# A change to a kernel

A Trainium2 kernel in raw Bass. Each change is traced through the code before it is run; then its result is given, and at the end why.

## The inputs

From the reference program:

~~~python
kernel_name = 'mk_audio_tower_d1_tok_aud1d768_r4_af593a'
~~~

The reference program's inputs, by name, type and shape:

~~~text
x: float32 [4, 120000]
L0_tok_cw0: float32 [128, 1, 10]
L0_tok_cb0: float32 [128]
L0_tok_gw0: float32 [128]
L0_tok_gb0: float32 [128]
L0_tok_cw1: float32 [128, 128, 3]
L0_tok_cb1: float32 [128]
L0_tok_gw1: float32 [128]
L0_tok_gb1: float32 [128]
L0_tok_cw2: float32 [128, 128, 3]
L0_tok_cb2: float32 [128]
L0_tok_gw2: float32 [128]
L0_tok_gb2: float32 [128]
L0_tok_cw3: float32 [128, 128, 3]
L0_tok_cb3: float32 [128]
L0_tok_gw3: float32 [128]
L0_tok_gb3: float32 [128]
L0_tok_cw4: float32 [128, 128, 3]
L0_tok_cb4: float32 [128]
L0_tok_gw4: float32 [128]
L0_tok_gb4: float32 [128]
L0_tok_cw5: float32 [128, 128, 2]
L0_tok_cb5: float32 [128]
L0_tok_gw5: float32 [128]
L0_tok_gb5: float32 [128]
L0_tok_pw: float32 [192, 128]
L0_tok_pb: float32 [192]
L0_attn_W_Q: float32 [12, 192, 64]
L0_attn_b_Q: float32 [12, 64]
L0_attn_W_K: float32 [12, 192, 64]
L0_attn_b_K: float32 [12, 64]
L0_attn_W_V: float32 [12, 192, 64]
L0_attn_b_V: float32 [12, 64]
L0_attn_W_O: float32 [12, 64, 192]
L0_attn_b_O: float32 [192]
L0_ffn_gate_w: float32 [192, 8]
L0_ffn_gate_b: float32 [8]
L0_ffn_w1: float32 [8, 192, 768]
L0_ffn_b1: float32 [8, 768]
L0_ffn_w2: float32 [8, 768, 192]
L0_ffn_b2: float32 [8, 192]
~~~

## The kernel

This version passes the check below. Parts that the changes do not touch are left out, as marked.

~~~python
from contextlib import ExitStack
import numpy as np
import concourse.bass as bass
from concourse import mybir
BATCH, SAMPLES = 4, 120000
COLS, PITCH = 125, 126
ROWS = [192, 96, 48, 24, 12, 6]
CONV_LAYERS, CH, GROUP = 6, 128, 4
TAPS0, STRIDE0 = 10, 5
PER_COL = SAMPLES // COLS
SUB, NBLK = 6, 32
WIN = STRIDE0 * (SUB - 1) + TAPS0
WSCALE = 64.0
BLK_STEP = SUB * STRIDE0
D, HEADS, DH, EXPERTS, FF = 192, 12, 64, 8, 768
D1 = D - 128
HALF = D // 2
CHUNKS = FF // 128
PAIRS = HEADS // 2
TOK = ROWS[5] * COLS
SEQ = TOK - 1
# ... lines 22 to 26 left out
SLOT_TILES = (BATCH * SEQ + EXPERTS * 127) // 128
# ... lines 28 to 34 left out
EARLY_COLS = -(-256 // ROWS[5])
# ... lines 36 to 125 left out
    return sum(engine in job[2] for job in JOBS[phase])
# ... lines 127 to 169 left out
def at(sem, phase, k, b=None, pr=None):
    setup, *each = COUNTS[sem]
    tower, pair, last_pair, post = each
# ... lines 173 to 202 left out
    return sum(engine in job[2] for job in JOBS[phase][:n + 1])
def norm_chunk_of(layer, row):
    before = sum(len(NORM_CHUNKS[i]) for i in range(1, layer))
    edge = 0
    for n, rows in enumerate(NORM_CHUNKS[layer]):
# ... lines 208 to 220 left out
def audio_tower(nc, ins, out):
    fp32, fp16, bf16, i32 = mybir.dt.float32, mybir.dt.float16, mybir.dt.bfloat16, mybir.dt.int32
# ... lines 223 to 225 left out
    with ctx:
        def sb(name, shape, dt=fp32):
            return ctx.enter_context(nc.sbuf_tensor(name, shape, dt))
        def sem(name):
            return ctx.enter_context(nc.semaphore(name))
        ident = sb("ident", [128, 128])
# ... lines 232 to 244 left out
        wscale_col = sb("wscale_col", [128, 1])
# ... lines 246 to 261 left out
        before = sb("before", [128, 128])
# ... lines 263 to 309 left out
        for l, first in enumerate((0, 0, H0, 0, H0)):
            both = rows_at(first, l).bitcast(fp16)
# ... lines 312 to 323 left out
        xt_parts = take(3 * TOK // 2).bitcast(fp16).rearrange("p (a t) -> p a t", a=3)
# ... lines 325 to 333 left out
        q_parts = take(TOK).bitcast(fp16).rearrange("p (a t) -> p a t", a=2)
        k_parts = take(TOK).bitcast(fp16).rearrange("p (a t) -> p a t", a=2)
        q_stack = take(TOK).bitcast(fp16).rearrange("p (h t) -> p h t", h=2)
        k_stack = take(2 * TOK).bitcast(fp16).rearrange("p (h a t) -> p h a t", h=2, a=2)
# ... lines 338 to 343 left out
        cwn = [None] + [take((2 if l == 5 else 3) * CH) for l in range(1, CONV_LAYERS)]
        cw0pad = take(SUB * 3 * WIN // 2).bitcast(fp16).rearrange("p (m k) -> p m k", m=SUB)
        pwn = take(2 * CH).rearrange("p (a c) -> p a c", a=2)
        EARLY = (EXPERTS + 2) * FF + (EXPERTS + 1) * CHUNKS * D + 2 * D
        cursor[0] = ARENA - EARLY
# ... lines 349 to 357 stand in the diff
        counts = take(EXPERTS)
        ntiles = take(EXPERTS)
        tiles_end = take(EXPERTS)
        jump = take(EXPERTS)
        tile_f = take(32)
# ... lines 363 to 369 left out
        expert_of_tile = take(16).bitcast(fp16)
        xtile, rest, out_tile, out_row, hid, hid_parts, x_parts = [], [], [], [], [], [], []
        for _ in range(2):
            xtile.append(take(D))
            rest.append(take(D + 1))
            out_tile.append(take(D))
            out_row.append(take(1))
            hid.append(take(FF))
            hid_parts.append(take(FF).bitcast(fp16).rearrange("p (a c t) -> p a c t", a=2, c=CHUNKS))
            x_parts.append(take(256).bitcast(fp16).rearrange("p (a k t) -> p a k t", a=2, k=2))
        assert cursor[0] + EXPERTS * FF // 2 <= heads_first - TT * ROW
        cursor[0] = heads_first - TT * ROW - EXPERTS * FF // 2
        assert cursor[0] >= zt_first
        w1a_high = take(EXPERTS * FF // 2).bitcast(fp16).rearrange("p (e f) -> p e f", e=EXPERTS)
        cursor[0] = heads_first
        w1a_raw = take(EXPERTS * FF).rearrange("p (e f) -> p e f", e=EXPERTS)
        w1a_low = take(EXPERTS * FF // 2).bitcast(fp16).rearrange("p (e f) -> p e f", e=EXPERTS)
        assert cursor[0] <= ARENA - EARLY, cursor[0]
        ps = ctx.enter_context(nc.psum_tensor("ps", [128, 8 * 512], fp32))
        def slot(n):
# ... lines 390 to 395 stand in the diff
        params_loaded = sem("params_loaded")
        slots_cleared = sem("slots_cleared")
        pads_ready = sem("pads_ready")
        cw0_stacked = sem("cw0_stacked")
        q_bias_scaled = sem("q_bias_scaled")
        expert_loaded = [sem(f"expert_loaded_{e}") for e in range(EXPERTS)]
        w1a_loaded, b2_loaded = sem("w1a_loaded"), sem("b2_loaded")
        w2_step, w2_split, b2_split = sem("w2_step"), sem("w2_split"), sem("b2_split")
        w1a_made, w1a_split, w1b_made, w1b_split = (sem(f"w1{half}_{done}") for half in "ab" for done in ("made", "split"))
        moe_consts = sem("moe_consts")
        tiles_ready = sem("tiles_ready")
        xtile_loaded = [sem(f"xtile_loaded_{par}") for par in range(2)]
        rest_loaded = [sem(f"rest_loaded_{par}") for par in range(2)]
        scatter_begun = [sem(f"scatter_begun_{par}") for par in range(2)]
# ... lines 410 to 416 stand in the diff
        def wait(eng, name, phase, k, b=None, pr=None):
            assert at(name, phase, k, 0, 0) > 0, (name, phase, k)
            eng.wait_ge(S[name], at(name, phase, k, b, pr))
        def first_layer_rows(a, piece):
            j, i = piece // 3, piece % 3
            rows = a[:, 24 * j * PITCH:24 * (j + 1) * PITCH].rearrange("p (k m c) -> p m k c", m=SUB, c=PITCH)
            return rows[:, 2 * i:2 * i + 2, :, :]
        def split_views(layer, piece):
# ... lines 425 to 428 left out
            cut = slice(r * PITCH, (r + NORM_CHUNKS[layer][piece]) * PITCH)
# ... lines 430 to 432 left out
        def _(sp):
            def load(dst, src, loaded=params_loaded):
                sp.dma_start(dst, src, allow_slow_non_contiguous=True).then_inc(loaded, 16)
# ... lines 436 to 466 left out
            def stack_heads(phase, b, pr=None):
                for hh in range(2):
                    if hh == 1 and phase == PAIR:
                        wait(sp, "ps_full", phase, job_index(phase, "s", (STEPS - 1,)) + 1, b, pr)
                    rows = slice(DH * hh, DH * hh + DH)
                    halves = [slice(DH * part, DH * part + DH) for part in range(2)]
                    if hh == 0:
                        wait(sp, "q_split", phase, 1, b, pr)
# ... lines 475 to 477 left out
                    if hh == 0:
                        wait(sp, "parts_ready", phase, 1, b, pr)
                    for part in range(2):
                        sp.dma_start(k_stack[halves[part], hh, :, :], k_parts[rows, :, :]
                                     ).then_inc(S[f"head{hh}_stacked"], 16)
            load_pair(0)
            sp.wait_ge(pads_ready, 3)
            sp.dma_start(slot_dram[SPARE_ROW:SPARE_ROW + 128, :], empty_slot[:, :]).then_inc(slots_cleared, 16)
            sp.wait_ge(S["w_split"], 1)
            load_pair(1)
            with sp.Fori(0, BATCH - 1) as b:
                stack_heads(TOWER, b)
                wait(sp, "w_split", TOWER, 1, b)
                load_pair(2)
                with sp.Fori(0, PAIRS - 3) as pr:
                    stack_heads(PAIR, b, pr)
                    wait(sp, "w_split", PAIR, 1, b, pr)
                    load_pair(pr + 3)
                for pr in (PAIRS - 3, PAIRS - 2):
                    stack_heads(PAIR, b, pr)
                    wait(sp, "w_split", PAIR, 1, b, pr)
                    load_pair(pr + 3 - PAIRS)
            b = BATCH - 1
# ... lines 501 to 507 stand in the diff
            wait(sp, "w_split", TOWER, 1, b)
            load_pair(2)
            load_experts(range(0, 2))
            sp.dma_start(b2_raw[0:EXPERTS, :], ins["L0_ffn_b2"]).then_inc(b2_loaded, 16)
            for pr in range(PAIRS - 1):
                stack_heads(PAIR, b, pr)
                wait(sp, "w_split", PAIR, 1, b, pr)
                load_pair((pr + 3) % PAIRS)
                load_experts(range(2 + 2 * pr, min(4 + 2 * pr, EXPERTS)))
            wait(sp, "ps_full", LAST_PAIR, len(JOBS[LAST_PAIR]), b)
            sp.dma_start(w1a_raw[HALF:HALF + 1, :, :], ins["L0_ffn_b1"].unsqueeze(0)).then_inc(w1a_loaded, 16)
            for e in range(EXPERTS):
                sp.dma_start(w1a_raw[0:HALF, e, :], ins["L0_ffn_w1"][e, 0:HALF, :]).then_inc(w1a_loaded, 16)
            wait(sp, "ends_ready", MOE, 0)
            for e in range(EXPERTS):
                end = sp.value_load(ends[0:1, e:e + 1], min_val=REGION * e, max_val=REGION * e + BATCH * SEQ)
                sp.dma_start(slot_dram[bass.ds(end, 128), :], empty_slot[:, :]).then_inc(slots_cleared, 16)
            def row_of(j):
                tile = tile_row[0:1, j:j + 1] if isinstance(j, int) else tile_row[0:1, bass.ds(j, 1)]
                return sp.value_load(tile, min_val=0, max_val=SPARE_ROW)
            def load_x(i, par, first=False):
                j = i * 2 + par
                if not first:
                    sp.wait_ge(xt_full, j - 1)
                sp.dma_start(xtile[par], slot_dram[bass.ds(row_of(j), 128), 0:D]).then_inc(xtile_loaded[par], 16)
            def load_rest(i, par, first=False):
                j = i * 2 + par
                if not first:
                    sp.wait_ge(y_taken, j - 1)
                sp.dma_start(rest[par], slot_dram[bass.ds(row_of(j), 128), D:ROW]).then_inc(rest_loaded[par], 16)
            wait(sp, "scattered", MOE, 0)
            sp.wait_ge(slots_cleared, 16 * (EXPERTS + 1))
            sp.wait_ge(tiles_ready, 1)
# ... lines 541 to 554 left out
            sp.wait_ge(out_scattered[0], 16 * (SLOT_TILES // 2 + 1))
            sp.wait_ge(out_scattered[1], 16 * (SLOT_TILES // 2))
        @block.gpsimd
        def _(pool):
# ... lines 559 to 601 left out
            def load_samples(b):
                x = ins["x"][b:b + 1, :] if isinstance(b, int) else ins["x"][bass.ds(b, 1), :]
                rows = x.rearrange("a (p n) -> (a p) n", n=PER_COL)
                pool.dma_start(xa[0:COLS, 0:PER_COL], rows).then_inc(S["x_loaded"], 16)
                pool.dma_start(xa[0:COLS - 1, PER_COL:PER_COL + STRIDE0], rows[1:COLS, 0:STRIDE0]
                               ).then_inc(S["x_loaded"], 16)
            def split_weights(phase, b=None, pr=None):
# ... lines 609 to 611 left out
                times = wscale_col[:, :].unsqueeze(2).to_broadcast([128, 3, 128])
# ... lines 613 to 615 left out
                g.tensor_tensor(wqkv1[:, :, :], wqkv1[:, :, :], times, ALU.mult).then_inc(S["w_step"], 1)
# ... lines 617 to 623 left out
            def split_next(b, pr):
                wait(pool, "head1_stacked", PAIR, 0, b, pr)
                once = ones_col[:, :].to_broadcast([128, TOK])
                for kind, full, parts in (("q", q_full, q_parts), ("k", k_full, k_parts)):
                    wait(pool, "act_freed", PAIR, freed(PAIR, ACT_ENGINE, job_index(PAIR, kind, ())), b, pr)
                    g.tensor_tensor(parts[:, 0, :], full, once, ALU.mult).then_inc(S[f"{kind}_high"], 1)
# ... lines 630 to 632 left out
            g.tensor_tensor(carry[:, 1:2], ones_col[:, :], ones_col[:, :], ALU.mult).then_inc(S["rows_free"], 1)
# ... lines 634 to 638 left out
            def tower_and_first_weights(b):
# ... lines 640 to 644 left out
                for p in range(LN_PARTS):
                    two = slice(2 * p, 2 * p + 2)
# ... lines 647 to 650 left out
            def end_of_batch(b):
# ... lines 652 to 655 left out
                g.tensor_tensor(carry[:, 0:1], ones_col[:, :], ones_col[:, :], ALU.mult
                                ).then_inc(S["scatters_begun"], 1)
                for t in range(TT):
                    rows = SEQ - 128 * (TT - 1) if t == TT - 1 else 128
                    pool.indirect_dma_start(out=slot_dram,
                                            out_offset=bass.IndirectOffsetOnAxis(ap=slots[0:rows, t:t + 1], axis=0),
                                            in_=token_rows[0:rows, t, :], in_offset=None
                                            ).then_inc(S["scattered"], 16)
                wait(pool, "scattered", POST, 16 * TT, b)
# ... lines 665 to 677 stand in the diff
                tower_and_first_weights(b)
                with pool.Fori(0, PAIRS - 1) as pr:
                    split_next(b, pr)
                    split_weights(PAIR, b, pr)
                end_of_batch(b)
# ... lines 683 to 706 left out
            def scatter_out(i, par, first=False):
                j = i * 2 + par
                pool.wait_ge(y_taken, j + 1)
# ... lines 710 to 725 left out
        def _(act):
# ... lines 727 to 731 left out
            for g, n, kind, args in jobs_of(SETUP):
                wait(act, "ps_full", SETUP, n + 1)
                if kind == "cw0t":
                    src = bank(g, 0).bitcast(fp16)[0:3 * WIN, 0:SUB * CH].rearrange("p (m c) -> p m c", m=SUB)
                    a.activation(cw0f[:, :], bank(g, 1)[0:TAPS0, 0:CH], ACT.Copy)
                    a.activation(cw0t[:, :, :], src, ACT.Copy).then_inc(S["act_freed"], 1)
                elif kind == "pwt":
                    a.activation(pwt[:, :], bank(g, 0)[:, 0:D], ACT.Copy).then_inc(S["act_freed"], 1)
                else:
                    a.activation(spare[:, n + 10:n + 11], bank(g, 0)[:, 0:1], ACT.Copy).then_inc(S["act_freed"], 1)
            def normalise(layer, b):
                wait(act, "affine_ready", TOWER, layer, b)
                r = 0
                for rows in NORM_CHUNKS[layer]:
                    src = ys[layer][:, r * PITCH:(r + rows) * PITCH]
                    dst = src
                    if layer == 5:
# ... lines 749 to 753 left out
                        src, dst = all_rows[:, :, EARLY_COLS:COLS], tokens[:, :, EARLY_COLS:COLS]
# ... lines 755 to 757 left out
            def attention_job(phase, g, n, kind, args, b, pr=None):
# ... lines 759 to 770 left out
                if kind in ("q", "k"):
                    if phase == PAIR:
                        wait(act, "parts_ready", phase, 0, b, pr)
                    dst, w = (q_parts, 0) if kind == "q" else (k_parts, 1)
# ... lines 775 to 778 left out
                    if phase == TOWER:
                        a.activation(dst[:, 0, :].rearrange("p (k n) -> p k n", k=2), src, ACT.Identity, bias=bias,
                                     scale=unscale)
                    a.activation(full.rearrange("p (k n) -> p k n", k=2), src, ACT.Identity, bias=bias,
                                 scale=unscale).then_inc(S["act_freed"], 1)
# ... lines 784 to 798 left out
                else:
# ... lines 800 to 804 left out
                    a.activation(z[0:m, i, DH * hh:DH * hh + DH], slot(g)[0:m, Z_AT:Z_AT + DH], ACT.Copy,
                                 scale=rinv[0:m, k:k + 1]).then_inc(S["act_freed"], 1)
            act.wait_ge(params_loaded, 16 * n_dmas[params_loaded])
            act.wait_ge(q_bias_scaled, 1)
            with act.Fori(0, BATCH) as b:
                layer = 0
                for g, n, kind, args in jobs_of(TOWER):
                    if kind == "conv":
# ... lines 813 to 816 left out
                        rows = cut[0]
                        dst = ys[layer][:, r * PITCH:(r + sum(cut)) * PITCH]
                        src = slot(g).rearrange("p (k n) -> p k n", k=2)[:, 0:len(cut), 0:rows * PITCH]
                        a.activation(dst.rearrange("p (k n) -> p k n", k=len(cut)), src, ACT.Identity,
                                     scale=1.0 / WSCALE).then_inc(S["act_freed"], 1)
                    elif kind == "conv0":
# ... lines 823 to 832 left out
                        a.activation(stage[:, piece % STAGES, :].rearrange("p (m n) -> p m n", m=2), src,
                                     ACT.Gelu_apprx_tanh,
                                     bias=affine[:, 1:2], scale=affine[:, 0:1]).then_inc(S["act_freed"], 1)
                    elif kind in ("q", "k", "v", "s"):
                        attention_job(TOWER, g, n, kind, args, b)
                    else:
                        assert kind == "xtr"
                        if layer == 5:
                            normalise(5, b)
                            layer = None
                            for p in range(LN_PARTS):
                                wait(act, "ln_scaled", TOWER, p + 1, b)
                                for i in (2 * p, 2 * p + 1):
                                    m = tile_rows(i)
                                    last = a.activation(xn_hi[0:m, i, :], h[0:m, i, :], ACT.Identity,
                                                        bias=lnb[0:m, i:i + 1], scale=lnr[0:m, i:i + 1])
                                last.then_inc(S["xn_high"], 1)
                        wait(act, "ps_full", TOWER, n + 1, b)
                        a.activation(xt_parts[:, args[0], :], bank(g, 0).bitcast(fp16)[:, 0:TOK], ACT.Copy
                                     ).then_inc(S["act_freed"], 1)
                with act.Fori(0, PAIRS - 1) as pr:
# ... lines 854 to 857 left out
                for g, n, kind, args in jobs_of(POST):
                    wait(act, "ps_full", POST, n + 1, b)
                    a.activation(xnt1[0:D1, 0:TOK], slot(g)[0:D1, 0:TOK], ACT.Copy).then_inc(S["act_freed"], 1)
            act.wait_ge(w1a_loaded, 16 * (EXPERTS + 1))
            wait(act, "ps_full", POST, job_index(POST, "wo", (1,)) + 1, BATCH - 1)
            for e in range(EXPERTS):
                a.activation(w1a_high[0:HALF + 1, e, :], w1a_raw[0:HALF + 1, e, :], ACT.Copy, scale=WSCALE
                             ).then_inc(w1a_made, 1)
            for e in range(EXPERTS):
# ... lines 867 to 889 stand in the diff
            state = {"phase": SETUP, "n": 0, "b": None, "pr": None}
            def enter(phase, b=None, pr=None):
                state.update(phase=phase, n=0, b=b, pr=pr)
            def step(ins_):
                state["n"] += 1
# ... lines 895 to 912 left out
            step(v.tensor_scalar(cw0s[:, :], cw0n[:, :], WSCALE, None, ALU.mult))
# ... lines 914 to 923 left out
            for n, (kind, args, who) in enumerate(JOBS[SETUP]):
# ... lines 925 to 931 left out
                v.scalar_tensor_tensor(out=cwt[l][:, 1, :, :], in0=src, scalar=WSCALE, in1=cwt[l][:, 0, :, :],
                                       op0=ALU.mult, op1=ALU.subtract).then_inc(S["dve_freed"], 1)
            def group_stats(layer, pieces, b):
# ... lines 935 to 938 left out
                v.scalar_tensor_tensor(out=ms[:, 1:2], in0=ms[:, 0:1], scalar=ms[:, 0:1], in1=mv[:, 1:2],
                                       op0=ALU.mult, op1=ALU.add).then_inc(S["channel_stats"], 1)
            def group_affine(phase, layer, g, n, b=None):
# ... lines 942 to 951 left out
                scale = affine[:, 0:1] if layer else tmp[:, 0:1]
# ... lines 953 to 963 left out
            def token_vars(tiles):
# ... lines 965 to 971 left out
                v.tensor_scalar(lnv[:, some], lnmv[:, some, 1], EPS, None, ALU.add).then_inc(S["var_ready"], 1)
# ... lines 973 to 978 left out
            def final_layernorm(meanwhile):
# ... lines 980 to 985 left out
                v.tensor_scalar(lnv[:, :], lnmv[:, :, 1], EPS, None, ALU.add).then_inc(S["var_ready"], 1)
# ... lines 987 to 989 left out
            def scaled_part(p, b):
                two = slice(2 * p, 2 * p + 2)
                wait(dve, "rstd_ready", TOWER, CONV_LAYERS + p, b)
                v.scalar_tensor_tensor(out=lnb[:, two], in0=lnmv[:, two, 0], scalar=-1.0, in1=lnr[:, two],
                                       op0=ALU.mult, op1=ALU.mult).then_inc(S["ln_scaled"], 1)
# ... lines 995 to 1017 left out
            def halo(layer, b):
                r = ROWS[layer] * PITCH
                high, low = hs[layer]
                v.tensor_copy(high[:, r:r + PITCH], high[:, 1:1 + PITCH])
                v.tensor_copy(low[:, r:r + PITCH], low[:, 1:1 + PITCH]).then_inc(S["halo_done"], 1)
            def split(unit, b):
                src, high, low = split_views(*unit)
                n = SPLITS.index(unit) + 1
                v.tensor_copy(high, src).then_inc(S["hi_done"], 1)
                dve.wait_ge(S["hi_done"], at("hi_done", TOWER, n, b))
                v.tensor_tensor(low, src, high, ALU.subtract).then_inc(S["lo_done"], 1)
# ... lines 1029 to 1031 left out
            def attention_job(phase, n, kind, args, b, pr=None):
                g = slot_of(phase, n)
                wait(dve, "ps_full", phase, n + 1, b, pr)
                if kind in ("q", "k"):
                    wait(dve, "act_freed", phase, freed(phase, ACT_ENGINE, n), b, pr)
                    full, dst = (q_full, q_parts) if kind == "q" else (k_full, k_parts)
# ... lines 1038 to 1054 left out
                else:
                    assert kind == "zt"
                    a = PAIRS - 1 if pr is None else pr
                    dst = zt[:, a, 0:TOK] if pr is None else zt[:, bass.ds(a, 1), 0:TOK].rearrange("p a t -> p (a t)")
                    bias = bqkv[:, 2, a:a + 1] if pr is None else bqkv[:, 2, bass.ds(a, 1)]
                    v.tensor_scalar(dst, slot(g)[:, 0:TOK], bias, None, ALU.add).then_inc(S["dve_freed"], 1)
# ... lines 1061 to 1070 left out
            def samples_job(phase, n, b=None):
                kind, args, _ = JOBS[phase][n]
                g = slot_of(phase, n)
                if kind == "xt":
# ... lines 1075 to 1078 left out
                    dst = xt[:, half * i:half * i + half, :].rearrange("p (k n) c -> p k (n c)", k=2)
                    v.tensor_copy(dst, src).then_inc(S["dve_freed"], 1)
                elif kind in ("gram", "taps"):
                    wait(dve, "ps_full", phase, n + 1, b)
                    dst, m = (gram, WIN) if kind == "gram" else (tap_sums, TAPS0)
                    v.tensor_copy(dst[:, 0:m], bank(g, 0)[0:m, 0:m])
                    v.tensor_copy(dst[:, m:m + 1], bank(g, 1)[0:m, 0:1]).then_inc(S["dve_freed"], 1)
# ... lines 1086 to 1106 left out
            v.tensor_scalar(bqkv[:, 0, :], bqkv[:, 0, :], SCALE, None, ALU.mult).then_inc(q_bias_scaled, 1)
# ... lines 1108 to 1111 left out
            with dve.Fori(0, BATCH) as b:
                enter(TOWER, b)
                pieces = 0
                for n, (kind, args, who) in enumerate(JOBS[TOWER]):
# ... lines 1116 to 1135 left out
                    elif kind == "conv":
# ... lines 1137 to 1141 left out
                        rows = ys[layer].rearrange("p (r c) -> p r c", c=PITCH)
# ... lines 1143 to 1197 left out
                for n, (kind, args, who) in enumerate(JOBS[POST]):
# ... lines 1199 to 1215 left out
                    elif kind == "tr":
                        v.tensor_copy(xnt0[:, 0:TOK], slot(g)[:, 0:TOK]).then_inc(S["dve_freed"], 1)
                    elif kind == "gate":
# ... lines 1219 to 1221 left out
                        v.tensor_tensor(logits[0:LASTM, TT - 1, :], src[0:LASTM, TT - 1, :], gate_b[0:LASTM, :],
                                        ALU.add).then_inc(S["dve_freed"], 1)
# ... lines 1224 to 1267 left out
            chain(v.tensor_tensor_scan(tiles_end, ones[:, 0:EXPERTS], ntiles, 0.0, ALU.mult, ALU.add))
            v.tensor_scalar(jump, ntiles, -128.0, float(REGION), ALU.mult, ALU.add)
            chain(v.tensor_tensor(over, tiles_end.unsqueeze(1).to_broadcast([128, 32, EXPERTS]),
                                  tile_ids[:, :].unsqueeze(2).to_broadcast([128, 32, EXPERTS]), ALU.is_le))
            chain(v.tensor_tensor(jumps, over, jump.unsqueeze(1).to_broadcast([128, 32, EXPERTS]), ALU.mult))
            chain(v.reduce_sum(tile_f, jumps, AX.X))
            chain(v.tensor_tensor(tile_f, tile_f, tile_firsts[:, :], ALU.add))
# ... lines 1275 to 1280 left out
            v.tensor_scalar(expert_of_tile, tile_expert_f, part_no, None, ALU.is_equal).then_inc(tiles_ready, 1)
            dve.wait_ge(b2_loaded, 16)
            v.tensor_scalar(b2_parts[0:EXPERTS, 0, :], b2_raw[0:EXPERTS, :], WSCALE, None, ALU.mult).then_inc(b2_split, 1)
            dve.wait_ge(b2_split, 1)
            v.scalar_tensor_tensor(out=b2_parts[0:EXPERTS, 1, :], in0=b2_raw[0:EXPERTS, :], scalar=WSCALE,
                                   in1=b2_parts[0:EXPERTS, 0, :], op0=ALU.mult, op1=ALU.subtract
                                   ).then_inc(b2_split, 1)
            for e in range(EXPERTS):
                dve.wait_ge(w1a_made, e + 1)
                v.scalar_tensor_tensor(out=w1a_low[0:HALF + 1, e, :], in0=w1a_raw[0:HALF + 1, e, :], scalar=WSCALE,
                                       in1=w1a_high[0:HALF + 1, e, :], op0=ALU.mult, op1=ALU.subtract
# ... lines 1292 to 1341 stand in the diff
        def _(pe):
            t = nc.tensor
            def slot_free(phase, n, b=None, pr=None):
                if phase in (PAIR, LAST_PAIR):
                    r = RING[phase][n] - 4
# ... lines 1347 to 1364 left out
            def keep_busy(g, times):
# ... lines 1366 to 1370 left out
            def samples_job(phase, n, b=None):
# ... lines 1372 to 1376 left out
                if kind == "xt":
# ... lines 1378 to 1380 left out
                    for i in range(half):
                        dst = bank(g, i // 8).bitcast(fp16)[0:3 * WIN, (i % 8) * PITCH:(i % 8 + 1) * PITCH]
# ... lines 1383 to 1415 left out
            for n, (kind, args, who) in enumerate(JOBS[SETUP]):
# ... lines 1417 to 1428 left out
                elif kind == "cw0t":
                    pe.wait_ge(cw0_stacked, 1)
                    dst = bank(n, 0).bitcast(fp16)
# ... lines 1432 to 1448 left out
            def projection_terms(w, cols):
                x_high, x_low, x_rest = (xt_parts[:, a, cols] for a in range(3))
# ... lines 1451 to 1536 left out
            with pe.Fori(0, BATCH) as b:
                for n, (kind, args, who) in enumerate(JOBS[TOWER]):
# ... lines 1539 to 1553 left out
                    elif kind == "conv":
# ... lines 1555 to 1558 left out
                        parts = [a.rearrange("p (r c) -> p r c", c=PITCH) for a in hs[layer - 1]]
# ... lines 1560 to 1602 left out
                for n, (kind, args, who) in enumerate(JOBS[POST]):
# ... lines 1604 to 1623 left out
                    elif kind == "gate":
                        wait(pe, "dve_freed", POST, freed(POST, DVE_ENGINE, job_index(POST, "tr", (0,))), b)
                        wait(pe, "act_freed", POST, freed(POST, ACT_ENGINE, job_index(POST, "tr", (1,))), b)
                        for i in range(TT):
                            m = tile_rows(i)
                            dst = bank(g, 0)[0:m, EXPERTS * i:EXPERTS * (i + 1)]
                            t.matmul(dst, xnt0[:, 128 * i:128 * i + m], gw0[:, :], start=True, stop=False)
                            last = t.matmul(dst, xnt1[0:D1, 128 * i:128 * i + m], gw1[:, :], start=False, stop=True)
# ... lines 1632 to 1635 left out
                        last = t.matmul(bank(g, 0)[:, 64:64 + TT * EXPERTS], ones[:, :], choice, start=True, stop=True)
                    else:
                        last = t.transpose(bank(g, 0)[:, 0:128], ident[:, :], ident[:, :])
                    last.then_inc(S["ps_full"], 1)
            wait(pe, "dve_step", MOE, 0)
            wait(pe, "act_freed", MOE, 0)
# ... lines 1642 to 1685 stand in the diff
            def two_tiles(i, first_y=False, more=True):
# ... lines 1687 to 1695 stand in the diff
            pe.wait_ge(w1a_split, EXPERTS)
# ... lines 1697 to 1713 stand in the diff
def kernel(**inputs):
    import concourse.bacc as bacc
    from concourse.bass_utils import run_bass_kernel_spmd
    nc = bacc.Bacc("TRN2", target_bir_lowering=False, num_devices=1)
    arrays, args = {}, {}
# ... lines 1719 to 1726 left out
~~~

## The check

Each version is built for the chip and then run in the instruction-level simulator with its race detector on. The run must end, and the outputs must be finite and agree with the reference within bounds. A version can fail by a data race, a semaphore race, a deadlock, NaN or inf, wrong values, a read of memory that it has not written, or a refusal by the build. The simulator fills memory that was never written with NaN and refuses most reads of bytes that still belong to an earlier tile.

## Change 1, to the kernel above

~~~diff
--- before.py
+++ after.py
@@ -349,9 +349,11 @@
         assert cursor[0] >= attention_end
         def expert_slots(n, ahead):
             region = take((EXPERTS + ahead) * n)
-            return region.rearrange("p (e n) -> p e n", n=n), region.bitcast(fp16).rearrange("p (e a n) -> p e a n", a=2, n=n)
+            return region.rearrange("p (e n) -> p e n", n=n), region.bitcast(fp16).rearrange("p (e n) -> p e n", n=2 * n)
         w1b_raw, w1b_parts = expert_slots(FF, 2)
-        w2_raw, w2_parts = expert_slots(CHUNKS * D, 1)
+        w2_raw, w2_both = expert_slots(CHUNKS * D, 1)
+        w2_raw = w2_raw.rearrange("p e (c d) -> p e c d", c=CHUNKS)
+        w2_parts = w2_both.rearrange("p e (c a d) -> p e c a d", c=CHUNKS, a=2)
         b2_raw = take(D)
         b2_parts = take(D).bitcast(fp16).rearrange("p (a d) -> p a d", a=2)
         cursor[0] = 0
@@ -390,6 +392,7 @@
             return ps[:, (n % 4) * 1024:(n % 4 + 1) * 1024]
         def bank(n, i):
             return ps[:, (n % 4) * 1024 + 512 * i:(n % 4) * 1024 + 512 * i + 512]
+        xt_bank, y_bank = bank(3, 1)[0:HALF, 0:256], bank(3, 0)
         S = {name: sem(name) for name in COUNTS}
         consts_ready = sem("consts_ready")
         weights_loaded = sem("weights_loaded")
@@ -410,7 +413,8 @@
         out_scattered = [sem(f"out_scattered_{par}") for par in range(2)]
         xt_full, hid_full, y_full = sem("xt_full"), sem("hid_full"), sem("y_full")
         xt_high, xt_taken, y_taken = sem("xt_high"), sem("xt_taken"), sem("y_taken")
-        hid_taken, hid_low, y_added = sem("hid_taken"), sem("hid_low"), sem("y_added")
+        gelu_done, hidt_full, hidt_high, hidt_low, y_added = (sem("gelu_done"), sem("hidt_full"), sem("hidt_high"),
+                                                              sem("hidt_low"), sem("y_added"))
         N_CONSTS = 26
         N_MOE_CONSTS = 3
         block = ctx.enter_context(nc.Block())
@@ -501,7 +505,7 @@
             def load_experts(some):
                 for e in some:
                     sp.dma_start(w1b_raw[0:HALF, e + 2, :], ins["L0_ffn_w1"][e, HALF:D, :]).then_inc(expert_loaded[e], 16)
-                    sp.dma_start(w2_raw[:, e + 1, :].rearrange("p (c d) -> p c d", c=CHUNKS),
+                    sp.dma_start(w2_raw[:, e + 1, :, :],
                                  ins["L0_ffn_w2"][e, :, :].rearrange("(c p) d -> p c d", p=128)
                                  ).then_inc(expert_loaded[e], 16)
             stack_heads(TOWER, b)
@@ -665,13 +669,13 @@
                 g.tensor_tensor(carry[:, 1:2], ones_col[:, :], ones_col[:, :], ALU.mult).then_inc(S["rows_free"], 1)
             def w2_high(e):
                 pool.wait_ge(expert_loaded[e], 32)
-                times = wscale_col[:, :].to_broadcast([128, CHUNKS * D])
-                g.tensor_tensor(w2_parts[:, e, 0, :], w2_raw[:, e + 1, :], times, ALU.mult).then_inc(w2_step, 1)
+                times = wscale_col[:, :].unsqueeze(2).to_broadcast([128, CHUNKS, D])
+                g.tensor_tensor(w2_parts[:, e, :, 0, :], w2_raw[:, e + 1, :, :], times, ALU.mult).then_inc(w2_step, 1)
                 pool.wait_ge(w2_step, 2 * e + 1)
-                g.tensor_tensor(w2_raw[:, e + 1, :], w2_raw[:, e + 1, :], times, ALU.mult).then_inc(w2_step, 1)
+                g.tensor_tensor(w2_raw[:, e + 1, :, :], w2_raw[:, e + 1, :, :], times, ALU.mult).then_inc(w2_step, 1)
             def w2_low(e):
                 pool.wait_ge(w2_step, 2 * e + 2)
-                g.tensor_tensor(w2_parts[:, e, 1, :], w2_raw[:, e + 1, :], w2_parts[:, e, 0, :], ALU.subtract
+                g.tensor_tensor(w2_parts[:, e, :, 1, :], w2_raw[:, e + 1, :, :], w2_parts[:, e, :, 0, :], ALU.subtract
                                 ).then_inc(w2_split, 1)
                 pool.wait_ge(w2_split, e + 1)
             with pool.Fori(0, BATCH - 1) as b:
@@ -867,23 +871,36 @@
                 act.wait_ge(expert_loaded[e], 32)
                 if e >= 2:
                     act.wait_ge(w1b_split, e - 1)
-                a.activation(w1b_parts[0:HALF, e, 0, :], w1b_raw[0:HALF, e + 2, :], ACT.Copy, scale=WSCALE
+                a.activation(w1b_parts[0:HALF, e, 0:FF], w1b_raw[0:HALF, e + 2, :], ACT.Copy, scale=WSCALE
                              ).then_inc(w1b_made, 1)
-            def take_hidden(j, par, first=False):
+            def gelu_hidden(j, par, first=False):
                 act.wait_ge(hid_full, j + 1)
                 if not first:
+                    act.wait_ge(hidt_full, j - 1)
+                src = slot(1 + par).rearrange("p (k n) -> p k n", k=2)[:, :, 0:FF // 2]
+                a.activation(hid[par].rearrange("p (k n) -> p k n", k=2), src, ACT.Gelu, scale=1.0 / WSCALE
+                             ).then_inc(gelu_done, 1)
+            def high_hidden(j, par, first=False):
+                act.wait_ge(hidt_full, j + 1)
+                if not first:
                     act.wait_ge(y_full, j - 1)
-                src = slot(1 + par)[:, 0:FF]
-                a.activation(hid[par], src, ACT.Gelu, scale=1.0 / WSCALE)
-                a.activation(hid_parts[par][:, 0, :, :].rearrange("p c t -> p (c t)"), src, ACT.Gelu,
-                             scale=1.0 / WSCALE).then_inc(hid_taken, 1)
+                a.activation(hid_parts[par][:, 0, :, :].rearrange("p c t -> p (c t)"), slot(0)[:, 0:FF], ACT.Copy
+                             ).then_inc(hidt_high, 1)
             wait(act, "ps_full", MOE, 0)
-            for par in range(2):
-                take_hidden(par, par, first=True)
-            with act.Fori(1, SLOT_TILES // 2) as i:
-                take_hidden(i * 2, 0)
-                take_hidden(i * 2 + 1, 1)
-            take_hidden(SLOT_TILES - 1, 0)
+            gelu_hidden(0, 0, first=True)
+            gelu_hidden(1, 1, first=True)
+            high_hidden(0, 0, first=True)
+            gelu_hidden(2, 0)
+            high_hidden(1, 1, first=True)
+            gelu_hidden(3, 1)
+            high_hidden(2, 0)
+            with act.Fori(2, SLOT_TILES // 2) as i:
+                for par in range(2):
+                    gelu_hidden(i * 2 + par, par)
+                    high_hidden(i * 2 + par - 1, 1 - par)
+            gelu_hidden(SLOT_TILES - 1, 0)
+            high_hidden(SLOT_TILES - 2, 1)
+            high_hidden(SLOT_TILES - 1, 0)
         @block.vector
         def _(dve):
             v = nc.vector
@@ -1292,50 +1309,55 @@
                                        ).then_inc(w1a_split, 1)
             for e in range(EXPERTS):
                 dve.wait_ge(w1b_made, e + 1)
-                v.scalar_tensor_tensor(out=w1b_parts[0:HALF, e, 1, :], in0=w1b_raw[0:HALF, e + 2, :], scalar=WSCALE,
-                                       in1=w1b_parts[0:HALF, e, 0, :], op0=ALU.mult, op1=ALU.subtract
+                v.scalar_tensor_tensor(out=w1b_parts[0:HALF, e, FF:2 * FF], in0=w1b_raw[0:HALF, e + 2, :], scalar=WSCALE,
+                                       in1=w1b_parts[0:HALF, e, 0:FF], op0=ALU.mult, op1=ALU.subtract
                                        ).then_inc(w1b_split, 1)
             def split_xt(j, par):
                 dve.wait_ge(xt_full, j + 1)
-                src = bank(0, par)[0:HALF, 0:256].rearrange("p (k t) -> p k t", k=2)
+                src = xt_bank.rearrange("p (k t) -> p k t", k=2)
                 v.tensor_copy(x_parts[par][0:HALF, 0, :, :], src).then_inc(xt_high, 1)
                 dve.wait_ge(xt_high, j + 1)
                 v.tensor_tensor(x_parts[par][0:HALF, 1, :, :], src, x_parts[par][0:HALF, 0, :, :], ALU.subtract
                                 ).then_inc(xt_taken, 1)
-            def split_hidden(j, par):
-                dve.wait_ge(hid_taken, j + 1)
-                v.tensor_tensor(hid_parts[par][:, 1, :, :], hid[par].rearrange("p (c t) -> p c t", c=CHUNKS),
-                                hid_parts[par][:, 0, :, :], ALU.subtract).then_inc(hid_low, 1)
+            def low_hidden(j, par):
+                dve.wait_ge(hidt_high, j + 1)
+                v.tensor_tensor(hid_parts[par][:, 1, :, :], slot(0)[:, 0:FF].rearrange("p (c t) -> p c t", c=CHUNKS),
+                                hid_parts[par][:, 0, :, :], ALU.subtract).then_inc(hidt_low, 1)
             def take_y(i, par, first=False):
                 j = i * 2 + par
                 dve.wait_ge(y_full, j + 1)
                 dve.wait_ge(rest_loaded[par], i * 16 + 16)
                 if not first:
                     dve.wait_ge(out_scattered[par], i * 16)
+                v.scalar_tensor_tensor(out=out_tile[par], in0=y_bank[:, 0:D], scalar=1.0 / WSCALE,
+                                       in1=rest[par][:, 0:D], op0=ALU.mult, op1=ALU.add).then_inc(y_added, 1)
                 v.tensor_copy(out_row[par], rest[par][:, D:D + 1])
-                v.scalar_tensor_tensor(out=out_tile[par], in0=bank(3, par)[:, 0:D], scalar=1.0 / WSCALE,
-                                       in1=rest[par][:, 0:D], op0=ALU.mult, op1=ALU.add).then_inc(y_taken, 1)
+                dve.wait_ge(y_added, j + 1)
+                v.scalar_tensor_tensor(out=out_tile[par], in0=y_bank[:, D:2 * D], scalar=1.0 / WSCALE,
+                                       in1=out_tile[par], op0=ALU.mult, op1=ALU.add).then_inc(y_taken, 1)
             split_xt(0, 0)
             split_xt(1, 1)
-            for par in range(2):
-                split_xt(2 + par, par)
-                split_hidden(par, par)
+            split_xt(2, 0)
+            split_xt(3, 1)
+            low_hidden(0, 0)
             for par in range(2):
                 split_xt(4 + par, par)
+                low_hidden(1 + par, 1 - par)
                 take_y(0, par, first=True)
-                split_hidden(2 + par, par)
             with dve.Fori(2, SLOT_TILES // 2 - 1) as i:
                 for par in range(2):
                     split_xt(i * 2 + 2 + par, par)
+                    low_hidden(i * 2 + par - 1, 1 - par)
                     take_y(i - 1, par)
-                    split_hidden(i * 2 + par, par)
             last = SLOT_TILES // 2
             split_xt(SLOT_TILES - 1, 0)
-            for par in range(2):
-                take_y(last - 2, par)
-                split_hidden(last * 2 - 2 + par, par)
+            low_hidden(SLOT_TILES - 4, 1)
+            take_y(last - 2, 0)
+            low_hidden(SLOT_TILES - 3, 0)
+            take_y(last - 2, 1)
+            low_hidden(SLOT_TILES - 2, 1)
             take_y(last - 1, 0)
-            split_hidden(SLOT_TILES - 1, 0)
+            low_hidden(SLOT_TILES - 1, 0)
             take_y(last - 1, 1)
             take_y(last, 0)
         @block.tensor
@@ -1642,44 +1664,52 @@
             wait(pe, "dve_freed", MOE, 0)
             pe.wait_ge(tiles_ready, 3)
             def make_xt(i, par):
+                j = i * 2 + par
                 pe.wait_ge(xtile_loaded[par], i * 16 + 16)
-                t.transpose(bank(0, par)[0:HALF, 0:128], xtile[par][:, 0:HALF], ident[:, :])
-                t.transpose(bank(0, par)[0:HALF, 128:256], xtile[par][:, HALF:D], ident[:, :]).then_inc(xt_full, 1)
+                if not isinstance(j, int) or j > 0:
+                    pe.wait_ge(xt_taken, j)
+                t.transpose(xt_bank[:, 0:128], xtile[par][:, 0:HALF], ident[:, :])
+                t.transpose(xt_bank[:, 128:256], xtile[par][:, HALF:D], ident[:, :]).then_inc(xt_full, 1)
             def make_hidden(e, j, par, first=False):
                 pe.wait_ge(xt_taken, j + 1)
                 if not first:
-                    pe.wait_ge(hid_taken, j - 1)
-                a_high = w1a_high[0:HALF + 1, bass.ds(e, 1), :].rearrange("p a f -> p (a f)")
-                a_low = w1a_low[0:HALF + 1, bass.ds(e, 1), :].rearrange("p a f -> p (a f)")
-                b_both = w1b_parts[0:HALF, bass.ds(e, 1), :, :].rearrange("p a b f -> p (a b f)")
-                x_high, x_low = (x_parts[par][:, part, :, :] for part in range(2))
+                    pe.wait_ge(gelu_done, j - 1)
+                high_low = [[parts[0:rows, bass.ds(e, 1), :].rearrange("p a f -> p (a f)") for parts in pair]
+                            for rows, pair in ((HALF + 1, (w1a_high, w1a_low)), (HALF, (w1b_parts,)))]
+                a_high, a_low = high_low[0]
+                b_both = high_low[1][0]
+                for k in range(2):
+                    f = slice(k * FF // 2, (k + 1) * FF // 2)
+                    low = slice(FF + k * FF // 2, FF + (k + 1) * FF // 2)
+                    dst = bank(1 + par, k)[:, 0:FF // 2]
+                    x_a, x_b = x_parts[par][0:HALF + 1, 0, 0, :], x_parts[par][0:HALF, 0, 1, :]
+                    t.matmul(dst, x_a, a_high[:, f], start=True, stop=False)
+                    t.matmul(dst, x_a, a_low[:, f], start=False, stop=False)
+                    t.matmul(dst, x_b, b_both[:, f], start=False, stop=False)
+                    t.matmul(dst, x_b, b_both[:, low], start=False, stop=False)
+                    t.matmul(dst, x_parts[par][0:HALF, 1, 0, :], a_high[0:HALF, f], start=False, stop=False)
+                    last = t.matmul(dst, x_parts[par][0:HALF, 1, 1, :], b_both[:, f], start=False, stop=True)
+                last.then_inc(hid_full, 1)
+            def make_hidt(j, par, first=False):
+                pe.wait_ge(gelu_done, j + 1)
+                if not first:
+                    pe.wait_ge(hidt_low, j)
                 for c in range(CHUNKS):
-                    f = slice(128 * c, 128 * c + 128)
-                    low = slice(FF + 128 * c, FF + 128 * c + 128)
-                    dst = slot(1 + par)[:, f]
-                    t.matmul(dst, a_high[:, f], x_high[0:HALF + 1, 0, :], start=True, stop=False)
-                    t.matmul(dst, a_high[0:HALF, f], x_low[0:HALF, 0, :], start=False, stop=False)
-                    t.matmul(dst, a_low[:, f], x_high[0:HALF + 1, 0, :], start=False, stop=False)
-                    t.matmul(dst, b_both[:, f], x_high[0:HALF, 1, :], start=False, stop=False)
-                    t.matmul(dst, b_both[:, f], x_low[0:HALF, 1, :], start=False, stop=False)
-                    last = t.matmul(dst, b_both[:, low], x_high[0:HALF, 1, :], start=False, stop=True)
-                last.then_inc(hid_full, 1)
+                    last = t.transpose(slot(0)[:, 128 * c:128 * c + 128], hid[par][:, 128 * c:128 * c + 128], ident[:, :])
+                last.then_inc(hidt_full, 1)
             def make_y(e, j, par, first=False):
-                pe.wait_ge(hid_low, j + 1)
+                pe.wait_ge(hidt_low, j + 1)
                 if not first:
-                    pe.wait_ge(y_taken, j - 1)
-                dst = bank(3, par)[:, 0:D]
-                both = w2_parts[:, bass.ds(e, 1), :, :].rearrange("p a b d -> p (a b d)")
+                    pe.wait_ge(y_taken, j)
+                both = w2_both[:, bass.ds(e, 1), :].rearrange("p a n -> p (a n)")
+                high, high_and_low = y_bank[:, 0:D], y_bank[:, 0:2 * D]
+                chosen = expert_of_tile[0:EXPERTS, j:j + 1] if isinstance(j, int) else expert_of_tile[0:EXPERTS, bass.ds(j, 1)]
                 for c in range(CHUNKS):
-                    high = both[:, c * D:(c + 1) * D]
-                    low = both[:, (CHUNKS + c) * D:(CHUNKS + c + 1) * D]
-                    t.matmul(dst, hid_parts[par][:, 0, c, :], high, start=c == 0, stop=False)
-                    t.matmul(dst, hid_parts[par][:, 0, c, :], low, start=False, stop=False)
-                    t.matmul(dst, hid_parts[par][:, 1, c, :], high, start=False, stop=False)
-                chosen = expert_of_tile[0:EXPERTS, j:j + 1] if isinstance(j, int) else expert_of_tile[0:EXPERTS, bass.ds(j, 1)]
-                chosen = chosen.to_broadcast([EXPERTS, 128])
-                t.matmul(dst, chosen, b2_parts[0:EXPERTS, 0, :], start=False, stop=False)
-                t.matmul(dst, chosen, b2_parts[0:EXPERTS, 1, :], start=False, stop=True).then_inc(y_full, 1)
+                    t.matmul(high_and_low, hid_parts[par][:, 0, c, :], both[:, 2 * c * D:2 * (c + 1) * D], start=c == 0,
+                             stop=False)
+                    t.matmul(high, hid_parts[par][:, 1, c, :], both[:, 2 * c * D:(2 * c + 1) * D], start=False, stop=False)
+                t.matmul(high_and_low, chosen.to_broadcast([EXPERTS, 128]), b2_parts[0:EXPERTS, :, :].rearrange("p a d -> p (a d)"),
+                         start=False, stop=True).then_inc(y_full, 1)
             def expert_of(j):
                 return pe.value_load(tile_expert[0:1, bass.ds(j, 1)] if not isinstance(j, int)
                                      else tile_expert[0:1, j:j + 1], min_val=0, max_val=EXPERTS - 1)
@@ -1687,9 +1717,10 @@
                 for par in range(2):
                     j = i * 2 + par
                     make_hidden(expert_of(j), j, par)
+                    make_hidt(j - 1, 1 - par)
                     if more or par == 0:
                         make_xt(i + 1, par)
-                    make_y(expert_of(j - 2), j - 2, par, first_y)
+                    make_y(expert_of(j - 2), j - 2, par, first=first_y and par == 0)
             pe.wait_ge(moe_consts, N_MOE_CONSTS)
             pe.wait_ge(w2_split, EXPERTS)
             pe.wait_ge(w1b_split, EXPERTS)
@@ -1697,17 +1728,22 @@
             pe.wait_ge(b2_split, 2)
             make_xt(0, 0)
             make_xt(0, 1)
-            for par in range(2):
-                make_hidden(expert_of(par), par, par, first=True)
-                make_xt(1, par)
+            make_hidden(expert_of(0), 0, 0, first=True)
+            make_xt(1, 0)
+            make_hidden(expert_of(1), 1, 1, first=True)
+            make_hidt(0, 0, first=True)
+            make_xt(1, 1)
             two_tiles(1, first_y=True)
             with pe.Fori(2, SLOT_TILES // 2 - 1) as i:
                 two_tiles(i)
             last = SLOT_TILES // 2
             two_tiles(last - 1, more=False)
             make_hidden(expert_of(last * 2), last * 2, 0)
-            for j in range(last * 2 - 2, SLOT_TILES):
-                make_y(expert_of(j), j, j % 2)
+            make_hidt(last * 2 - 1, 1)
+            make_y(expert_of(last * 2 - 2), last * 2 - 2, 0)
+            make_hidt(last * 2, 0)
+            make_y(expert_of(last * 2 - 1), last * 2 - 1, 1)
+            make_y(expert_of(last * 2), last * 2, 0)
 _INS = (["x"] + [f"L0_tok_{p}{l}" for l in range(CONV_LAYERS) for p in ("cw", "cb", "gw", "gb")]
         + ["L0_tok_pw", "L0_tok_pb"] + [f"L0_attn_{p}_{q}" for q in "QKVO" for p in ("W", "b")]
         + ["L0_ffn_gate_w", "L0_ffn_gate_b", "L0_ffn_w1", "L0_ffn_b1", "L0_ffn_w2", "L0_ffn_b2"])
~~~

### Trace

1. Hunks in order.
 - `expert_slots` returns a flat fp16 view. `w2_raw` becomes p e c d, and `w2_parts` interleaves high and low per chunk.
 - `xt_bank` = bank(3,1), which is bank 7. `y_bank` = bank(3,0), which is bank 6.
 - `hid_taken` and `hid_low` go. `gelu_done`, `hidt_full`, `hidt_high`, `hidt_low` come, and `y_added` stays.
 - The SP w2 load and the Pool w2 splits take the new views.
 - ACT: `gelu_hidden` reads slot 1 or 2. `high_hidden` reads slot(0), banks 0 and 1.
 - DVE: `split_xt` reads bank 7, `low_hidden` reads slot(0), and `take_y` has two adds.
 - PE: hidden is token-major, `make_hidt` transposes, `make_y` uses 384 columns, and the order is new.

2. Sizes. TOK = 6·125 = 750, SEQ = 749, SLOT_TILES = (2996+1016)//128 = 31, last = 15. FF = 768, CHUNKS = 6, D = 192, HALF = 96.

3. Does the w2 layout agree between writer and reader? Pool writes `w2_parts[:, e, :, 0, :]` and `[:, e, :, 1, :]`, at offsets 2cD and 2cD+D of the slot's 2304 fp16. `make_y` reads `both[:, 2 * c * D:2 * (c + 1) * D]` as high then low, and `(2 * c + 1) * D` ends the high part. They agree. A slot is 1152 fp32 = 2304 fp16, so parts e fill exactly raw slot e, which held raw e-1. Overwriting it needs w2_low(e-1) finished, and `pool.wait_ge(w2_split, e + 1)` in `w2_low` supplies that if w2_low(e-1) is called before w2_high(e). The calls are left out; the old contiguous high half also lay inside raw e-1, so the needed order is the same. `times` broadcasts [128,1,1] to [128,6,192], matching both operands.

4. w1b: the flat slot has 1536 fp16. ACT writes 0:FF and DVE writes FF:2*FF. PE reads `b_both[:, f]` and `b_both[:, low]` with low = FF + k·384. The bytes are those of the old a=0 and a=1 planes.

5. `make_hidden` arithmetic. The stationary operand is x [97 or 96, 128] and the moving one is 384 columns, so the output is [128, 384] in one bank. The terms are xh·ah, xh·al, xbh·bh, xbh·bl, xl·ah, xbl·bh: the same six as the removed lines. The bias row 96 enters with `x_a` of 97 rows against both a parts. `start=True` occurs once per bank, since k picks the bank, so no group clears another's bits.

6. `gelu_hidden` reads [128, 2, 384] at stride 512 and writes hid as [128, 2, 384] contiguous. Token-major fp32 results. `make_hidt` transposes six 128-square fp32 blocks with fp32 `ident` into columns 0 to 767: four in bank 0, two in bank 1. Transposes only overwrite here, and nothing accumulates in these two banks, so sharing a bank among them is harmless. The result is feature by token per chunk, which is what `hid_parts[par][:, 0, c, :]` supplies as stationary.

7. `make_y`: at c = 0 the first matmul starts all 384 columns. Later ones add, with low-hidden·high landing in columns 0:D only. The last adds [8, 384] of b2 high and low. All 384 columns have their bits set by then. `take_y` adds both halves over WSCALE to rest. Does the second add see the first's result? `dve.wait_ge(y_added, j + 1)` follows the first add's `then_inc(y_added, 1)`, so the read after write has the semaphore that the Trainium skill's VectorE page asks for. Each add takes one PSUM input.

8. Bank 7: transposes j wait `xt_taken` >= j, so tile j-1 has been read. DVE waits `xt_full` >= j+1. j = 0 skips the wait; MOE waits `act_freed` and `dve_freed` precede it. x_parts[par] is rewritten by split j after `xt_full` j+1, and PE issues xt j after hidden j-2 (hidden 0 then xt 2; hidden 1, hidt 0, xt 3; hidden 2, hidt 1, xt 4). The skill's PSUM page has matmuls completing in program order, which closes the write after read.

9. Banks 0 and 1: hidt j waits `hidt_low` >= j. Low j-1 itself waited `hidt_high` >= j, so both the ACT and DVE reads are over. ACT and DVE are also ordered against each other there. Banks 2 to 5: hidden j waits `gelu_done` >= j-1, so gelu j-2 has left that slot. Bank 6: y j waits `y_taken` >= j; only y 0 is `first`, because `first=first_y and par == 0` makes y 1 wait for 1.

10. SBUF reuse. gelu j overwrites hid[par] after `hidt_full` >= j-1, so hidt j-2 is done. high j overwrites hid_parts after `y_full` >= j-1, so y j-2 is done, and y j-2 had waited for low j-2. low j follows high j, so its plane is covered through ACT's wait. rest and out_row: `y_taken` sits on the last DVE instruction of `take_y`, in a strict FIFO, after all reads and the row copy.

11. Counts. ACT: gelu 0, 1, high 0, gelu 2, high 1, gelu 3, high 2; i = 2 gives gelu 4, high 3, gelu 5, high 4; i = 14 ends gelu 29, high 28; then gelu 30, high 29, high 30. DVE: split 0 to 3, low 0; split 4, low 1, take 0; split 5, low 2, take 1; i = 2 gives split 6, low 3, take 2; i = 13 ends split 29, low 26, take 25; then split 30, low 27, take 26, low 28, take 27, low 29, take 28, low 30, take 29, take 30. All 31 each, in order, parities right.

12. Deadlock? Middle trip, PE at j: hidden j needs split j; hidt j-1 needs gelu j-1 and low j-2; xt j+2 needs split j+1; y j-2 needs low j-2 and take j-3. DVE's step n is split n, low n-3, take n-4. Low j-2 and take j-3 lie in step n = j+1, which starts with split j+1, fed by xt j+1 from PE's step j-1; y j-3 is also there. No cycle. ACT: high k-1 needs hidt k-1 and y k-3, both ahead of hidden k+1, which gelu k+1 needs.

13. Start: gelu 1 stands before high 0, and PE issues hidden 1 before hidt 0. Split 3 needs xt 3, behind hidt 0, which needs only gelu 0. End: hidden 30, hidt 29 (low 28), y 28, hidt 30 (gelu 30, low 29), y 29 (take 28), y 30. Low 28 stands before take 27, whose y 27 is already issued; low 29 before take 28. High 30 needs `y_full` 29, which y 28 gives. It drains.

14. SP: the load loop, lines 541 to 554, is left out. load_x m waits `xt_full` m-1, so xt m-2, which now hangs on take m-8 at the furthest. A block on this wait would need SP to issue load_x m before load_rest m-8; nothing shown suggests it. The unseen parts of `scatter_out` cannot be checked for removed semaphore names.

15. Forecast: no fault found. The riskiest new access is the shared slot(0), written per tile by PE and read by two engines; `pe.wait_ge(hidt_low, j)` together with `dve.wait_ge(hidt_high, j + 1)` closes it. The remaining doubt is in the left-out SP and Pool loops. A pass is expected.

Verdict before the run: it passes the check (chance of passing: 88 in 100).

### Result

The version passed the check. It also gave the right result on a Trainium2 chip.

## Why change 1 passed

A near version failed with a data race:

~~~text
PsumBankConflict: PSUM bank conflict (core 0): PE WRITE(ps) and the earlier DVE READ(ps) both use PSUM bank 1, partitions 0-31, and nothing orders them: the earlier instruction is DVE instruction #2326 and engine PE is only synchronized with DVE instructions through #2324.
Prior Instruction I-3815 : DVE TensorTensor wait:S[xt_high]>=3 out=[dt.float16@arena_set+6246:[[81144, 96], [1, 256]]] in=[dt.float32@ps_set+768:[[4096, 96], [1, 256]], dt.float16@arena_set+5990:[[81144, 96], [1, 256]]] op=AluOpType.subtract  update:S[xt_taken]++1
[cut]
~~~

From that version to this one:

~~~diff
--- before.py
+++ after.py
@@ -393,5 +393,5 @@
         def bank(n, i):
             return ps[:, (n % 4) * 1024 + 512 * i:(n % 4) * 1024 + 512 * i + 512]
-        xt_bank = bank(0, 1)[0:HALF, 256:512]
+        xt_bank, y_bank = bank(3, 1)[0:HALF, 0:256], bank(3, 0)
         S = {name: sem(name) for name in COUNTS}
         consts_ready = sem("consts_ready")
@@ -1330,9 +1330,9 @@
                 if not first:
                     dve.wait_ge(out_scattered[par], i * 16)
-                v.scalar_tensor_tensor(out=out_tile[par], in0=bank(3, par)[:, 0:D], scalar=1.0 / WSCALE,
+                v.scalar_tensor_tensor(out=out_tile[par], in0=y_bank[:, 0:D], scalar=1.0 / WSCALE,
                                        in1=rest[par][:, 0:D], op0=ALU.mult, op1=ALU.add).then_inc(y_added, 1)
                 v.tensor_copy(out_row[par], rest[par][:, D:D + 1])
                 dve.wait_ge(y_added, j + 1)
-                v.scalar_tensor_tensor(out=out_tile[par], in0=bank(3, par)[:, D:2 * D], scalar=1.0 / WSCALE,
+                v.scalar_tensor_tensor(out=out_tile[par], in0=y_bank[:, D:2 * D], scalar=1.0 / WSCALE,
                                        in1=out_tile[par], op0=ALU.mult, op1=ALU.add).then_inc(y_taken, 1)
             split_xt(0, 0)
@@ -1701,7 +1701,7 @@
                 pe.wait_ge(hidt_low, j + 1)
                 if not first:
-                    pe.wait_ge(y_taken, j - 1)
+                    pe.wait_ge(y_taken, j)
                 both = w2_both[:, bass.ds(e, 1), :].rearrange("p a n -> p (a n)")
-                high, high_and_low = bank(3, par)[:, 0:D], bank(3, par)[:, 0:2 * D]
+                high, high_and_low = y_bank[:, 0:D], y_bank[:, 0:2 * D]
                 chosen = expert_of_tile[0:EXPERTS, j:j + 1] if isinstance(j, int) else expert_of_tile[0:EXPERTS, bass.ds(j, 1)]
                 for c in range(CHUNKS):
@@ -1721,5 +1721,5 @@
                     if more or par == 0:
                         make_xt(i + 1, par)
-                    make_y(expert_of(j - 2), j - 2, par, first_y)
+                    make_y(expert_of(j - 2), j - 2, par, first=first_y and par == 0)
             pe.wait_ge(moe_consts, N_MOE_CONSTS)
             pe.wait_ge(w2_split, EXPERTS)
~~~

The easiest place to break was PSUM bank sharing between `split_xt` and the new transposes. `make_hidt` writes `slot(0)[:, 128 * c:128 * c + 128]`, so c = 4 and 5 fall in bank 1. It waits only on `gelu_done` and `hidt_low`, never on `xt_taken`. `xt_bank, y_bank = bank(3, 1)[0:HALF, 0:256], bank(3, 0)` keeps x in bank 7, where `pe.wait_ge(xt_taken, j)` orders each rewrite after the DVE reads.

The near version had `xt_bank = bank(0, 1)[0:HALF, 256:512]`. Its message shows the DVE subtract, after `xt_high` >= 3 and hence `split_xt(2, 0)`, reading at `ps_set+768`, the upper half of bank 1. The PE write it met is likely `make_hidt(0, 0, first=True)`: the last wait before it that concerns the split is `xt_taken` >= 2 in hidden 1. The columns are disjoint, but by the message and the skill's PSUM page the unit is bank by 32-partition quadrant, not address.

To free bank 7, y now has one bank instead of two, so `pe.wait_ge(y_taken, j - 1)` became `pe.wait_ge(y_taken, j)`, and `first=first_y and par == 0` makes y 1 wait too. A run with the older y wait on the single bank: not run.

The trace in hindsight. The forecast was right. Steps 8 and 9 decided it by giving each bank its own wait: bank 7 by `xt_taken`, banks 0 and 1 by `hidt_low` and `hidt_high`, banks 2 to 5 by `gelu_done`, bank 6 by `y_taken`. The 31 tiles, the orders in step 11 and the cycle test in steps 12 and 13 recount the same.

Step 3 leaned on the unseen calls of `w2_high` and `w2_low`, and step 14 on the left-out SP loads and `scatter_out`; the passing run settles these for the simulator, and the chip run gave the right result. Step 6's "Transposes only overwrite" was taken without a line; the PSUM page states that for 1- and 2-byte elements, while these are fp32.

To carry over. When a change moves PSUM tiles, list every writer and reader per bank, not per column range, and check that a wait joins each cross-engine pair. When two buffers shrink to one, check that the reuse wait tightens by one tile, the second tile's first use included.
